# A change to a kernel

A Trainium2 kernel in Tile for eight cores. Each change is traced through the code before it is run; then its result is given, and at the end why.

## The inputs

From the reference program:

~~~python
kernel_name = 'mk_prb_d1_jaxref_r4_faa65b'
~~~

The reference program's inputs, by name, type and shape, before any split over the cores:

~~~text
L0_attn_x: bfloat16 [16, 512, 256]
L0_attn_Wq: bfloat16 [512, 256]
L0_attn_Wkv_down: bfloat16 [64, 256]
L0_attn_Wk_up: bfloat16 [512, 64]
L0_attn_Wv_up: bfloat16 [512, 64]
L0_attn_Wo: bfloat16 [256, 512]
L0_ffn_w_gate: bfloat16 [704, 256]
L0_ffn_w_up: bfloat16 [704, 256]
L0_ffn_w_down: bfloat16 [256, 704]
~~~

## The kernel

This version passes the check below.

~~~python
import concourse.bass as bass
from concourse import mybir
from concourse.kernels.custom_comms.mesh import tile_mesh_allgather_device
from concourse.libnrt import PhysicalAddress, get_dma_mask_from_physical, logical_to_physical_core_id
F32 = mybir.dt.float32
F16 = mybir.dt.float16
BF = mybir.dt.bfloat16
I32 = mybir.dt.int32
U16 = mybir.dt.uint16
A = mybir.AluOpType
AF = mybir.ActivationFunctionType
X = mybir.AxisListType.X
ALL = ("core_a", "core_b", "hbm")
GROUPS = [list(range(8))]
NT = 8
NH = 16
LEAD = 4
MAGIC = 1.5 * 2.0**22
NORM_ON_ACT = range(0, NH, 2)
def input_shard_spec():
    return {
        "L0_attn_x": (ALL, None, None),
        "L0_ffn_w_gate": (("core_a", "core_b"), "hbm"),
        "L0_ffn_w_up": (("core_a", "core_b"), "hbm"),
        "L0_ffn_w_down": (ALL, None),
    }
def gather_on_rank0(tc, cc, recv, out, mine):
    for arm in tc.SwitchCoreId([mybir.EngineType.Pool]):
        me = arm.logical % 8
        phys = [logical_to_physical_core_id(arm.logical - me + r, arm.node_id_4, trn_type="TRN2") for r in range(8)]
        masks = [get_dma_mask_from_physical(p, phys[0]) for p in phys]
        to = PhysicalAddress.from_phys(phys[0])
        cc.remote_dma(out[:, me], mine, remote_sem=recv, pid=to.pnc, routing_id=to.rid, dma_engine_mask=masks[me])
        if me == 0:
            cc.wait_inc(recv, sum(m.bit_count() for m in masks), acquire=[out])
def v16(ap):
    return ap.rearrange("p (b j) -> p b j", j=16)
def ajb(ap):
    return ap.rearrange("p (a j b) -> p a j b", a=4, j=16)
def bc(ap):
    return ap.rearrange("p (a b) -> p a b", a=4)[:, :, None, :].to_broadcast([128, 4, 16, 11])
def fp4_grid(nc, pool, P, F, y, y3, out, scale_bc, tag):
    e = pool.tile([P, F], F32, name="e_" + tag, bufs=2 if tag == "x" else 1)
    nc.vector.tensor_scalar(e[:].bitcast(I32), y.bitcast(I32), 0x7F800000, None, A.bitwise_and)
    nc.vector.tensor_scalar(e[:], e[:], 1.0, MAGIC, A.max, A.mult)
    nc.gpsimd.tensor_tensor(y, y, e[:], A.add)
    nc.gpsimd.tensor_tensor(y, y, e[:], A.subtract)
    nc.gpsimd.tensor_tensor(out, y3, scale_bc, A.mult)
def kernel(tc, ins, outs):
    nc = tc.nc
    out = outs[0]
    x = ins["L0_attn_x"]
    with (
        tc.sbuf_pool(name="const", bufs=1) as cp,
        tc.sbuf_pool(name="work", bufs=2) as wp,
        tc.sbuf_pool(name="pexp", bufs=3) as ep,
        tc.psum_pool(name="psA", bufs=2) as pA,
        tc.psum_pool(name="psB", bufs=3) as pB,
        tc.psum_pool(name="psC", bufs=3) as pC,
        tc.manual_schedule(engines={mybir.EngineType.PE}),
    ):
        xb = cp.tile([128, NT, 256], BF, name="xb")
        xf = x[:, :, :].rearrange("b (t p) d -> p (b t) d", p=128)
        nc.sync.dma_start(out=xb[:, 0:2, :], in_=xf[:, 0:2, :])
        nc.scalar.dma_start(out=xb[:, 2:4, :], in_=xf[:, 2:4, :])
        wkv = cp.tile([64, 256], BF, name="wkv")
        nc.scalar.dma_start(out=wkv[:], in_=ins["L0_attn_Wkv_down"][:, :])
        wk = cp.tile([128, 4, 64], BF, name="wk")
        nc.scalar.dma_start(out=wk[:], in_=ins["L0_attn_Wk_up"][:, :].rearrange("(k p) m -> p k m", p=128))
        wq = cp.tile([128, 4, 256], BF, name="wq")
        nc.scalar.dma_start(out=wq[:], in_=ins["L0_attn_Wq"][:, :].rearrange("(k p) m -> p k m", p=128))
        for i in range(2, 4):
            nc.sync.dma_start(out=xb[:, 2 * i : 2 * i + 2, :], in_=xf[:, 2 * i : 2 * i + 2, :])
        wgu = cp.tile([88, 4, 128], BF, name="wgu")
        nc.sync.dma_start(out=wgu[:, 0:2, :], in_=ins["L0_ffn_w_gate"][:, :].rearrange("(h p) c -> p h c", p=88))
        nc.sync.dma_start(out=wgu[:, 2:4, :], in_=ins["L0_ffn_w_up"][:, :].rearrange("(h p) c -> p h c", p=88))
        wd = cp.tile([32, 704], BF, name="wd")
        nc.sync.dma_start(out=wd[:], in_=ins["L0_ffn_w_down"][:, :])
        wv = cp.tile([128, 4, 64], BF, name="wv")
        nc.sync.dma_start(out=wv[:], in_=ins["L0_attn_Wv_up"][:, :].rearrange("(k p) m -> p k m", p=128))
        wo = cp.tile([128, 2, 512], BF, name="wo")
        nc.sync.dma_start(out=wo[:], in_=ins["L0_attn_Wo"][:, :].rearrange("(k p) m -> p k m", p=128))
        warm = cp.tile([128, 512], BF, name="warm")
        nc.vector.memset(warm[:], 0.0)
        mhalf = cp.tile([128, 4], F32, name="mhalf")
        nc.vector.memset(mhalf[:], -0.5)
        idf = cp.tile([128, 128], F32, name="idf")
        nc.gpsimd.memset(idf[:], 0.0)
        nc.gpsimd.affine_select(
            out=idf[:], in_=idf[:], compare_op=A.not_equal, fill=1.0, base=0,
            pattern=[[-1, 128]], channel_multiplier=1,
        )
        idh = cp.tile([128, 128], F16, name="idh")
        nc.vector.tensor_copy(idh[:], idf[:])
        idb = cp.tile([128, 128], BF, name="idb")
        nc.vector.tensor_copy(idb[:], idf[:])
        LT = [cp.tile([128, 1024], F16, name=f"LT{i}") for i in range(2)]
        QA = [cp.tile([128, 8, 512], F16, name=f"QA{i}") for i in range(2)]
        LR = [slice(0, 64), slice(64, 128)]
        ZR = [slice(64, 128), slice(0, 64)]
        OR = [slice(64, 65), slice(0, 1)]
        for i in range(2):
            eng = (nc.vector, nc.gpsimd)[i]
            eng.memset(LT[i][ZR[i], :], 0.0)
            eng.memset(LT[i][OR[i], :], -1.0)
            for g in (0, 4):
                eng.memset(QA[i][ZR[i], g : g + 4, :], 0.0)
        Ln = cp.tile([128, NT, 65], F16, name="Ln")
        nc.gpsimd.memset(Ln[:, :, 64:65], 1.0)
        def warm_up(n):
            for _ in range(n):
                pwm = pB.tile([128, 512], F32, name="pwm", tag="B")
                nc.tensor.matmul(pwm[:], warm[:, 0:128], warm[:], start=True, stop=True)
        st = cp.tile([128, NT, 6], F32, name="st")
        mv = cp.tile([128, NT, 2], F32, name="mv")
        rstd = cp.tile([128, NT], F32, name="rstd")
        nmean = cp.tile([128, NT], F32, name="nmean")
        xn = cp.tile([128, NT, 256], F16, name="xn")
        xn32 = cp.tile([128, NT, 256], F32, name="xn32")
        xnT = cp.tile([128, 2, 1024], F16, name="xnT")
        def layernorm(hb):
            ts = range(4 * hb, 4 * hb + 4)
            sl = slice(4 * hb, 4 * hb + 4)
            for t in ts:
                nc.vector.bn_stats(st[:, t, :], xb[:, t, :])
                nc.vector.bn_aggr(mv[:, t, :], st[:, t, :])
            nc.vector.tensor_scalar(rstd[:, sl], mv[:, sl, 1], 1e-5, None, A.add)
            nc.gpsimd.tensor_tensor(rstd[:, sl], rstd[:, sl], mhalf[:], A.pow)
            nc.vector.scalar_tensor_tensor(nmean[:, sl], mv[:, sl, 0], -1.0, rstd[:, sl], A.mult, A.mult)
            for t in ts:
                nc.vector.tensor_scalar(xn[:, t, :], xb[:, t, :], mv[:, t, 0:1], rstd[:, t : t + 1], A.subtract, A.mult)
            for k in range(2):
                pt = pC.tile([128, 4, 128], F16, name="pt", tag="C")
                for t in ts:
                    nc.tensor.transpose(pt[:, t - 4 * hb, :], xn[:, t, k * 128 : k * 128 + 128], idh[:])
                nc.scalar.copy(xnT[:, k, hb * 512 : hb * 512 + 512], pt[:].rearrange("p a b -> p (a b)"))
        wkvT = cp.tile([128, 2, 128], F16, name="wkvT")
        Mw = cp.tile([128, 2, 4, 128], F16, name="Mw")
        def weights_qk():
            pw = pC.tile([128, 2, 64], BF, name="pw", tag="C")
            for k in range(2):
                nc.tensor.transpose(pw[:, k, :], wkv[:, k * 128 : k * 128 + 128], idb[0:64, 0:64])
            nc.scalar.copy(wkvT[:, :, 0:64], pw[:])
            nc.scalar.copy(wkvT[:, :, 64:128], pw[:])
            for par in range(2):
                pm = pA.tile([128, 2, 4, 64], F32, name="pm", tag="A")
                for mt in range(2):
                    for pr in range(4):
                        nc.tensor.matmul(
                            pm[:, mt, pr, :],
                            wq[64 * par : 64 * par + 64, pr, mt * 128 : mt * 128 + 128],
                            wk[64 * par : 64 * par + 64, pr, :],
                            start=True, stop=True,
                        )
                nc.scalar.mul(Mw[:, :, :, 64 * par : 64 * par + 64], pm[:], 0.125)
        def latents(b):
            tk = slice(b * 512, b * 512 + 512)
            pl = pA.tile([128, 512], F32, name="pl", tag="A")
            for k in range(2):
                nc.tensor.matmul(pl[:], wkvT[:, k, :], xnT[:, k, tk], start=(k == 0), stop=(k == 1))
            nc.vector.tensor_copy(LT[0][0:64, tk], pl[0:64, :])
            nc.scalar.copy(LT[1][64:128, tk], pl[64:128, :])
        def latents_n(b):
            pn = pA.tile([128, 4, 64], F32, name="pn", tag="A")
            for t in range(4):
                for k in range(2):
                    nc.tensor.matmul(
                        pn[:, t, :], xnT[:, k, (4 * b + t) * 128 : (4 * b + t + 1) * 128], wkvT[:, k, 0:64],
                        start=(k == 0), stop=(k == 1),
                    )
            nc.scalar.copy(Ln[:, 4 * b : 4 * b + 4, 0:64], pn[:])
        def queries(g):
            b, pr = divmod(g, 4)
            pq = pA.tile([128, 512], F32, name="pq", tag="A")
            for k in range(2):
                nc.tensor.matmul(
                    pq[:], Mw[:, k, pr, :], xnT[:, k, b * 512 : b * 512 + 512], start=(k == 0), stop=(k == 1)
                )
            nc.scalar.copy(QA[0][0:64, g, :], pq[0:64, :])
            nc.scalar.copy(QA[1][64:128, g, :], pq[64:128, :])
        def quant_w(w3, P, NB, tag):
            F = NB * 16
            am = wp.tile([P, NB], F32, name="am_" + tag)
            nc.vector.tensor_reduce(am[:], w3, X, A.max, apply_absolute_value=True)
            nc.vector.tensor_scalar(am[:], am[:], 1.0 / 6.0, 1e-12, A.mult, A.max)
            iv = wp.tile([P, NB], F32, name="iv_" + tag)
            nc.vector.reciprocal(iv[:], am[:])
            nc.vector.tensor_scalar(iv[:], iv[:], 1.0 - 2.0**-22, None, A.mult)
            y = wp.tile([P, F], F32, name="y_" + tag, bufs=1)
            nc.gpsimd.tensor_tensor(v16(y[:]), w3, iv[:, :, None].to_broadcast([P, NB, 16]), A.mult)
            return y, am
        wguq = cp.tile([88, 4, 128], F16, name="wguq")
        wdq = cp.tile([32, 704], F16, name="wdq")
        wsend = cp.tile([128, 544], F16, name="wsend")
        wall = cp.tile([128, 8, 544], F16, name="wall")
        def quant_weights():
            nc.gpsimd.memset(wsend[64:128, 512:544], 0.0)
            fl = "p a b -> p (a b)"
            y, am = quant_w(v16(wgu[:].rearrange(fl)), 88, 32, "gu")
            fp4_grid(
                nc, wp, 88, 512, y[:], v16(y[:]), v16(wguq[:].rearrange(fl)), am[:, :, None].to_broadcast([88, 32, 16]), "gu"
            )
            y, am = quant_w(v16(wd[:]), 32, 44, "d")
            fp4_grid(
                nc, wp, 32, 704, y[:], y[:].rearrange("p (a b j) -> p a b j", a=4, j=16),
                wdq[:].rearrange("p (a j b) -> p a b j", a=4, j=16),
                am[:].rearrange("p (a b) -> p a b", a=4)[:, :, :, None].to_broadcast([32, 4, 11, 16]), "d",
            )
        def send_weights():
            pg = pC.tile([128, 4, 88], F16, name="pg", tag="C")
            for i in range(4):
                nc.tensor.transpose(pg[:, i, :], wguq[:, i, :], idh[0:88, 0:88])
            nc.vector.tensor_copy(
                wsend[:, 0:352].rearrange("p (m j b) -> p m j b", m=2, j=16),
                pg[:].rearrange("p a b -> p (a b)").rearrange("p (m b j) -> p m j b", m=2, j=16),
            )
            pd = pC.tile([128, 6, 32], F16, name="pd", tag="C")
            for c in range(6):
                n = 128 if c < 5 else 64
                nc.tensor.transpose(pd[0:n, c, :], wdq[:, c * 128 : c * 128 + n], idh[0:32, 0:32])
            ds = wsend[:, 352:544].rearrange("p (c o) -> p c o", c=6)
            nc.vector.tensor_copy(ds[:, 0:5, :], pd[:, 0:5, :])
            nc.vector.tensor_copy(ds[0:64, 5, :], pd[0:64, 5, :])
            tile_mesh_allgather_device(tc, wall[:], wsend[:], "R p f -> S p R f", replica_groups=GROUPS)
        wak = wall[:].rearrange("p (a k) n -> p a k n", k=2)
        def w_up(m, k, hf):
            return wak[:, 2 * hf : 2 * hf + 2, k, 176 * m : 176 * m + 176]
        def w_down(c, n):
            return wall[0:n, :, 352 + 32 * c : 384 + 32 * c]
        woT = cp.tile([128, 4, 256], BF, name="woT")
        BT = cp.tile([128, 4, 256], F16, name="BT")
        def weights_vo(step):
            if step == 0:
                pwo = pC.tile([128, 4, 256], BF, name="pwo", tag="C")
                for dt_ in range(4):
                    for ot in range(2):
                        nc.tensor.transpose(
                            pwo[:, dt_, ot * 128 : ot * 128 + 128], wo[:, ot, dt_ * 128 : dt_ * 128 + 128], idb[:]
                        )
                nc.scalar.copy(woT[:], pwo[:])
                return
            half = step - 1
            pb = pC.tile([128, 2, 256], F32, name="pb", tag="C")
            for par in range(2):
                ps = slice(64 * par, 64 * par + 64)
                for i in range(2):
                    pr = 2 * half + i
                    nc.tensor.matmul(pb[ps, i, :], wv[ps, pr, :], woT[ps, pr, :], start=True, stop=True)
            nc.scalar.copy(BT[:, 2 * half : 2 * half + 2, :], pb[:])
        xq = cp.tile([128, NT, 256], F16, name="xq")
        xqT = cp.tile([128, 2, 1024], F16, name="xqT")
        def normal_x(t2):
            for t in (t2, t2 + 1):
                nc.scalar.activation(
                    xn32[:, t, :], xb[:, t, :], AF.Identity, bias=nmean[:, t : t + 1], scale=rstd[:, t : t + 1]
                )
        def quant_x(t2):
            fl = "p t (b j) -> p (t b) j"
            d3 = xn32[:, t2 : t2 + 2, :].rearrange(fl, j=16)
            am = wp.tile([128, 32], F32, name="am_x")
            nc.vector.tensor_reduce(am[:], d3, X, A.max, apply_absolute_value=True)
            nc.vector.tensor_scalar(am[:], am[:], 1.0 / 6.0, 1e-12, A.mult, A.max)
            iv = wp.tile([128, 32], F32, name="iv_x")
            nc.vector.reciprocal(iv[:], am[:])
            y = wp.tile([128, 512], F32, name="y_x")
            nc.gpsimd.tensor_tensor(v16(y[:]), d3, iv[:, :, None].to_broadcast([128, 32, 16]), A.mult)
            fp4_grid(
                nc, wp, 128, 512, y[:], v16(y[:]), xq[:, t2 : t2 + 2, :].rearrange(fl, j=16),
                am[:, :, None].to_broadcast([128, 32, 16]), "x",
            )
        def xq_transpose(t2):
            px = pC.tile([128, 2, 2, 128], F16, name="px", tag="C")
            for i in range(2):
                for k in range(2):
                    nc.tensor.transpose(px[:, k, i, :], xq[:, t2 + i, k * 128 : k * 128 + 128], idh[:])
            nc.scalar.copy(xqT[:, :, t2 * 128 : t2 * 128 + 256], px[:].rearrange("p k t c -> p k (t c)"))
        On = cp.tile([128, NT, 512], F16, name="On")
        OT = cp.tile([128, 4, 1024], F16, name="OT")
        mcs, PTs, pos_ = {}, {}, {}
        def head(h):
            g, par = divmod(h, 2)
            return g, par, g // 4, g % 4
        def s_max(h, qt):
            g, par, b, pr = head(h)
            if par == 0 and qt == 0:
                mcs[g] = wp.tile([128, 2, 4], F16, name="mc", bufs=3)
            ps = pB.tile([128, 512], F32, name="ps", tag="B")
            nc.tensor.matmul(
                ps[:], QA[par][:, g, qt:512:4], LT[par][:, b * 512 : b * 512 + 512],
                start=True, stop=True,
            )
            nc.vector.tensor_reduce(mcs[g][:, par, qt : qt + 1], ps[:], X, A.max)
            if qt == 3:
                nc.sync.dma_start(out=QA[par][OR[par], g, :], in_=mcs[g][:, par, :])
        def scores(h, kt):
            g, par, b, pr = head(h)
            if kt == 0:
                PTs[h] = ep.tile([128, 4, 512], F16, name="PT")
            sT = pA.tile([128, 512], F32, name="sT", tag="A")
            ks = slice((4 * b + kt) * 128, (4 * b + kt) * 128 + 128)
            nc.tensor.matmul(sT[:], LT[par][:, ks], QA[par][:, g, :], start=True, stop=True)
            nc.scalar.activation(PTs[h][:, kt, :], sT[:], AF.Exp)
        def av(h, qt):
            g, par, b, pr = head(h)
            if qt == 0:
                pos_[h] = pC.tile([128, 4, 65], F32, name="po", tag="C")
            for kt in range(4):
                nc.tensor.matmul(
                    pos_[h][:, qt, :], PTs[h][:, kt, qt * 128 : qt * 128 + 128], Ln[:, 4 * b + kt, :],
                    start=(kt == 0), stop=(kt == 3),
                )
            if qt == 3:
                po = pos_[h]
                rl = wp.tile([128, 4], F32, name="rl")
                nc.vector.reciprocal(rl[:], po[:, :, 64])
                hh = 2 * pr + par
                if h in NORM_ON_ACT:
                    for q in range(4):
                        nc.scalar.mul(On[:, 4 * b + q, hh * 64 : hh * 64 + 64], po[:, q, 0:64], rl[:, q : q + 1])
                else:
                    nc.vector.tensor_tensor(
                        On[:, 4 * b : 4 * b + 4, hh * 64 : hh * 64 + 64], po[:, :, 0:64],
                        rl[:, :, None].to_broadcast([128, 4, 64]), A.mult,
                    )
        def o_transpose(g):
            b, pr = divmod(g, 4)
            pot = pC.tile([128, 4, 128], F16, name="pot", tag="C")
            for qt in range(4):
                nc.tensor.transpose(pot[:, qt, :], On[:, 4 * b + qt, pr * 128 : pr * 128 + 128], idh[:])
            nc.scalar.copy(OT[:, pr, b * 512 : b * 512 + 512], pot[:].rearrange("p a b -> p (a b)"))
        def scores2(s, i):
            qh, h = s // 8, 8 + s % 8
            g, par, b, pr = head(h)
            if i == 0:
                PTs[NH + s] = ep.tile([128, 4, 256], F16, name="PT2")
            sT = pA.tile([128, 2, 256], F32, name="sT2", tag="A")
            for k in range(2):
                ks = slice((4 + 2 * i + k) * 128, (4 + 2 * i + k) * 128 + 128)
                nc.tensor.matmul(
                    sT[:, k, :], LT[par][:, ks], QA[par][:, g, 256 * qh : 256 * qh + 256], start=True, stop=True
                )
            nc.scalar.activation(PTs[NH + s][:, 2 * i : 2 * i + 2, :], sT[:], AF.Exp)
        def av2(s, i):
            qh, hh_ = s // 8, s % 8
            if i == 0:
                pos_[NH + s] = pC.tile([128, 2, 65], F32, name="po2", tag="C")
            po = pos_[NH + s]
            for kt in range(4):
                nc.tensor.matmul(
                    po[:, i, :], PTs[NH + s][:, kt, i * 128 : i * 128 + 128], Ln[:, 4 + kt, :],
                    start=(kt == 0), stop=(kt == 3),
                )
            if i == 1:
                rl = wp.tile([128, 2], F32, name="rl2")
                nc.vector.reciprocal(rl[:], po[:, :, 64])
                t0 = 4 + 2 * qh
                if s % 2 == 0:
                    for q in range(2):
                        nc.scalar.mul(On[:, t0 + q, hh_ * 64 : hh_ * 64 + 64], po[:, q, 0:64], rl[:, q : q + 1])
                else:
                    nc.vector.tensor_tensor(
                        On[:, t0 : t0 + 2, hh_ * 64 : hh_ * 64 + 64], po[:, :, 0:64],
                        rl[:, :, None].to_broadcast([128, 2, 64]), A.mult,
                    )
        def o_transpose2(pr, qh):
            t0 = 4 + 2 * qh
            pot = pC.tile([128, 2, 128], F16, name="pot2", tag="C")
            for q in range(2):
                nc.tensor.transpose(pot[:, q, :], On[:, t0 + q, pr * 128 : pr * 128 + 128], idh[:])
            nc.scalar.copy(OT[:, pr, t0 * 128 : t0 * 128 + 256], pot[:].rearrange("p a b -> p (a b)"))
        hh = cp.tile([128, NT, 704], F16, name="hh")
        mine = cp.tile([128, NT, 256], BF, name="mine")
        acc = cp.tile([128, 2, 256], F32, name="acc")
        hqs, hqTs = {}, {}
        def ffn_up(t, hf):
            pgu = []
            for m, pool, tag in ((0, pA, "A"), (1, pC, "C")):
                p2 = pool.tile([128, 2, 176], F32, name="p2" + tag, tag=tag)
                for k in range(2):
                    nc.tensor.matmul(
                        p2[:], xqT[:, k, t * 128 : t * 128 + 128], w_up(m, k, hf), start=(k == 0), stop=(k == 1)
                    )
                pgu.append(p2)
            sg = wp.tile([128, 2, 176], F32, name="sg", bufs=3)
            nc.scalar.activation(sg[:], pgu[0][:], AF.Silu)
            nc.vector.scalar_tensor_tensor(
                hh[:, t, 352 * hf : 352 * hf + 352].rearrange("p (a n) -> p a n", a=2),
                sg[:], 2.0**-7, pgu[1][:], A.mult, A.mult,
            )
        def ffn_quant(t):
            h = hh[:, t, :]
            hm = wp.tile([128, 44], F32, name="hm", bufs=3)
            nc.vector.tensor_reduce(hm[:], h.rearrange("p (a j b) -> p a b j", a=4, j=16), X, A.max, apply_absolute_value=True)
            nc.vector.tensor_scalar(hm[:], hm[:], 2.0**21 / 6.0, 1e-12 * 2.0**14, A.mult, A.max)
            hi = wp.tile([128, 44], F32, name="hi", bufs=3)
            nc.vector.reciprocal(hi[:], hm[:])
            hi16 = wp.tile([128, 44], F16, name="hi16", bufs=3)
            nc.vector.tensor_scalar(hi16[:], hi[:], 128.0, 60000.0, A.mult, A.min)
            yh = wp.tile([128, 704], F16, name="yh", bufs=3)
            nc.vector.tensor_tensor(ajb(yh[:]), ajb(h), bc(hi16[:]), A.mult)
            yu = yh[:].bitcast(U16)
            nc.vector.tensor_scalar(yu, yu, 255, None, A.add)
            nc.vector.tensor_scalar(yu, yu, 0xFE00, None, A.bitwise_and)
            hq = wp.tile([128, 704], BF, name="hq", bufs=3)
            nc.gpsimd.tensor_tensor(ajb(hq[:]), ajb(yh[:]), bc(hm[:]), A.mult)
            hqs[t] = hq
        def hq_transpose(t):
            hq = hqs.pop(t)
            pht = pC.tile([128, 6, 128], BF, name="pht", tag="C")
            for c in range(6):
                n = 128 if c < 5 else 64
                nc.tensor.transpose(pht[0:n, c, :], hq[:, c * 128 : c * 128 + n], idb[:])
            hqT = wp.tile([128, 6, 128], BF, name="hqT", bufs=3)
            nc.scalar.copy(hqT[:, 0:5, :], pht[:, 0:5, :])
            nc.scalar.copy(hqT[0:64, 5, :], pht[0:64, 5, :])
            hqTs[t] = hqT
        def ffn_down(t, prs):
            hqT = hqTs.pop(t)
            pf = pC.tile([128, 256], F32, name="pf", tag="C")
            nc.tensor.matmul(pf[:], idb[:], xb[:, t, :], start=True, stop=False)
            for pr in prs:
                nc.tensor.matmul(pf[:], OT[:, pr, t * 128 : t * 128 + 128], BT[:, pr, :], start=False, stop=False)
            pf3 = pf[:].rearrange("p (r o) -> p r o", r=8)
            for c in range(6):
                n = 128 if c < 5 else 64
                nc.tensor.matmul(pf3, hqT[0:n, c, :], w_down(c, n), start=False, stop=(c == 5))
            if len(prs) == 4:
                nc.scalar.copy(mine[:, t, :], pf[:])
            else:
                nc.scalar.copy(acc[:, t - 6, :], pf[:])
        def attn_out(t, prs):
            pf = pC.tile([128, 256], F32, name="pf2", tag="C")
            for pr in prs:
                nc.tensor.matmul(
                    pf[:], OT[:, pr, t * 128 : t * 128 + 128], BT[:, pr, :], start=(pr == prs[0]), stop=(pr == prs[-1])
                )
            nc.vector.tensor_tensor(mine[:, t, :], pf[:], acc[:, t - 6, :], A.add)
        of = out[:, :, :].rearrange("(r b) (t p) d -> p r b t d", r=8, p=128)
        CH = ((0, 2), (2, 2), (4, 2), (6, 1), (7, 1))
        evs = {t0: cp.tile([128, 8, n, 256], BF, name=f"every{t0}") for t0, n in CH}
        def clear_out():
            for e in evs.values():
                nc.gpsimd.memset(e[:].bitcast(F32), 0.0)
        def send_out(i):
            t0, n = CH[i]
            gather_on_rank0(tc, cc, cc.sems[i], evs[t0][:], mine[:, t0 : t0 + n, :])
            for t in range(n):
                nc.sync.dma_start(out=of[:, :, t0 // 4, t0 % 4 + t, :], in_=evs[t0][:, :, t, :])
        def slot(h, fill=()):
            fill = list(fill)
            for i in range(4):
                if h < 8:
                    scores(h, i)
                for hm in lead.get(h, []):
                    s_max(hm, i)
                if h >= 1:
                    av(h - 1, i)
                if i == 1 and h % 2 == 1 and h >= 3:
                    o_transpose((h - 3) // 2)
                if i < len(fill):
                    fill[i]()
            for f in fill[4:]:
                f()
        def hslot(s, fill=()):
            fill = list(fill)
            for i in range(2):
                if s < 16:
                    scores2(s, i)
                if s < 4:
                    s_max(14 + s // 2, 2 * (s % 2) + i)
                if s >= 1:
                    av2(s - 1, i)
                if s >= 3 and s % 2 == 1 and i == 0:
                    o_transpose2((s - 3) // 2 % 4, (s - 3) // 8)
                if i < len(fill):
                    fill[i]()
            for f in fill[2:]:
                f()
        warm_up(14)
        weights_qk()
        layernorm(0)
        latents(0)
        queries(0)
        for qt in range(4):
            s_max(0, qt)
        queries(1)
        for qt in range(4):
            s_max(1, qt)
        latents_n(0)
        quant_weights()
        queries(2)
        for qt in range(4):
            s_max(2, qt)
        layernorm(1)
        queries(3)
        for qt in range(4):
            s_max(3, qt)
        latents(1)
        latents_n(1)
        lead = {h: [h + 4] for h in range(8)}
        L = lambda f, *a: (lambda: f(*a))
        slot(0, [L(queries, 4), L(send_weights), L(normal_x, 0), L(quant_x, 0)])
        slot(1, [L(queries, 5), L(normal_x, 2), L(quant_x, 2)])
        slot(2, [L(queries, 6), L(weights_vo, 0)])
        slot(3, [L(weights_vo, 1), L(queries, 7), L(normal_x, 4), L(quant_x, 4), L(weights_vo, 2)])
        slot(4, [L(xq_transpose, 0), L(normal_x, 6), L(quant_x, 6)])
        slot(5, [L(xq_transpose, 2)])
        slot(6, [L(xq_transpose, 4)])
        slot(7, [L(xq_transpose, 6)])
        clear_out()
        for t in range(NT):
            for hf in range(2):
                ffn_up(t, hf)
            if t < 4:
                av(7, t)
            if t == 6:
                o_transpose(3)
            s_max(12 + t // 4, t % 4)
        ffn_quant(0)
        D = lambda t, n=4: L(ffn_down, t, range(n))
        T = lambda t: L(hq_transpose, t)
        Q = lambda t: L(ffn_quant, t)
        W = lambda i: L(send_out, i)
        with tc.collective(replica_groups=GROUPS, shared_outs=[e[:] for e in evs.values()], sems=len(CH)) as cc:
            hslot(0)
            hslot(1, [Q(1)])
            hslot(2, [T(0)])
            hslot(3, [Q(2), D(0)])
            hslot(4, [T(1)])
            hslot(5, [Q(3), D(1), W(0)])
            hslot(6, [Q(4), T(2)])
            hslot(7, [D(2)])
            hslot(8, [T(3), Q(5)])
            hslot(9, [T(4), D(3), Q(6), W(1)])
            hslot(10, [D(4), Q(7)])
            hslot(11, [T(5)])
            hslot(12, [D(5), T(6), W(2)])
            hslot(13, [D(6, 1)])
            hslot(14, [T(7)])
            hslot(15, [D(7, 2)])
            hslot(16)
            o_transpose2(3, 1)
            attn_out(6, range(1, 4))
            send_out(3)
            attn_out(7, range(2, 4))
            send_out(4)
~~~

## The check

Each version is built for the chip and then run in the instruction-level simulator with its race detector on. The run must end, and the outputs must be finite and agree with the reference within bounds. A version can fail by a data race, a semaphore race, a deadlock, NaN or inf, wrong values, a read of memory that it has not written, or a refusal by the build. The simulator fills memory that was never written with NaN and refuses most reads of bytes that still belong to an earlier tile. Tile gives a tile its slot at its first write; tiles of one tag take their slots in the order in which the code first writes them, while other ready work may be reordered; a deadlock over slots is found when the kernel is built.

## Change 1, to the kernel above

~~~diff
--- before.py
+++ after.py
@@ -14,7 +14,7 @@
 GROUPS = [list(range(8))]
 NT = 8
 NH = 16
-LEAD = 4
+LEAD = 3
 MAGIC = 1.5 * 2.0**22
 NORM_ON_ACT = range(0, NH, 2)
 def input_shard_spec():
@@ -121,6 +121,7 @@
         def layernorm(hb):
             ts = range(4 * hb, 4 * hb + 4)
             sl = slice(4 * hb, 4 * hb + 4)
+            sl = slice(4 * hb, 4 * hb + 4)
             for t in ts:
                 nc.vector.bn_stats(st[:, t, :], xb[:, t, :])
                 nc.vector.bn_aggr(mv[:, t, :], st[:, t, :])
@@ -129,6 +130,8 @@
             nc.vector.scalar_tensor_tensor(nmean[:, sl], mv[:, sl, 0], -1.0, rstd[:, sl], A.mult, A.mult)
             for t in ts:
                 nc.vector.tensor_scalar(xn[:, t, :], xb[:, t, :], mv[:, t, 0:1], rstd[:, t : t + 1], A.subtract, A.mult)
+        def xn_transpose(hb):
+            ts = range(4 * hb, 4 * hb + 4)
             for k in range(2):
                 pt = pC.tile([128, 4, 128], F16, name="pt", tag="C")
                 for t in ts:
@@ -171,7 +174,7 @@
             nc.scalar.copy(Ln[:, 4 * b : 4 * b + 4, 0:64], pn[:])
         def queries(g):
             b, pr = divmod(g, 4)
-            pq = pA.tile([128, 512], F32, name="pq", tag="A")
+            pq = pC.tile([128, 512], F32, name="pq", tag="C")
             for k in range(2):
                 nc.tensor.matmul(
                     pq[:], Mw[:, k, pr, :], xnT[:, k, b * 512 : b * 512 + 512], start=(k == 0), stop=(k == 1)
@@ -225,8 +228,8 @@
         wak = wall[:].rearrange("p (a k) n -> p a k n", k=2)
         def w_up(m, k, hf):
             return wak[:, 2 * hf : 2 * hf + 2, k, 176 * m : 176 * m + 176]
-        def w_down(c, n):
-            return wall[0:n, :, 352 + 32 * c : 384 + 32 * c]
+        def w_down(c):
+            return wall[:, :, 352 + 32 * c : 384 + 32 * c]
         woT = cp.tile([128, 4, 256], BF, name="woT")
         BT = cp.tile([128, 4, 256], F16, name="BT")
         def weights_vo(step):
@@ -333,7 +336,8 @@
             g, par, b, pr = head(h)
             if i == 0:
                 PTs[NH + s] = ep.tile([128, 4, 256], F16, name="PT2")
-            sT = pA.tile([128, 2, 256], F32, name="sT2", tag="A")
+            pool, tag = (pA, "A") if s < 6 or i == 0 else (pB, "B")
+            sT = pool.tile([128, 2, 256], F32, name="sT2", tag=tag)
             for k in range(2):
                 ks = slice((4 + 2 * i + k) * 128, (4 + 2 * i + k) * 128 + 128)
                 nc.tensor.matmul(
@@ -371,7 +375,10 @@
         hh = cp.tile([128, NT, 704], F16, name="hh")
         mine = cp.tile([128, NT, 256], BF, name="mine")
         acc = cp.tile([128, 2, 256], F32, name="acc")
-        hqs, hqTs = {}, {}
+        hqT_s = {}
+        hq_s = [cp.tile([128, 768], BF, name=f"hq{i}") for i in range(3)]
+        for i in range(3):
+            nc.gpsimd.memset(hq_s[i][:, 704:768], 0.0)
         def ffn_up(t, hf):
             pgu = []
             for m, pool, tag in ((0, pA, "A"), (1, pC, "C")):
@@ -401,29 +408,26 @@
             yu = yh[:].bitcast(U16)
             nc.vector.tensor_scalar(yu, yu, 255, None, A.add)
             nc.vector.tensor_scalar(yu, yu, 0xFE00, None, A.bitwise_and)
-            hq = wp.tile([128, 704], BF, name="hq", bufs=3)
-            nc.gpsimd.tensor_tensor(ajb(hq[:]), ajb(yh[:]), bc(hm[:]), A.mult)
-            hqs[t] = hq
+            nc.gpsimd.tensor_tensor(ajb(hq_s[t % 3][:, 0:704]), ajb(yh[:]), bc(hm[:]), A.mult)
         def hq_transpose(t):
-            hq = hqs.pop(t)
             pht = pC.tile([128, 6, 128], BF, name="pht", tag="C")
             for c in range(6):
-                n = 128 if c < 5 else 64
-                nc.tensor.transpose(pht[0:n, c, :], hq[:, c * 128 : c * 128 + n], idb[:])
-            hqT = wp.tile([128, 6, 128], BF, name="hqT", bufs=3)
-            nc.scalar.copy(hqT[:, 0:5, :], pht[:, 0:5, :])
-            nc.scalar.copy(hqT[0:64, 5, :], pht[0:64, 5, :])
-            hqTs[t] = hqT
+                nc.tensor.transpose(pht[:, c, :], hq_s[t % 3][:, c * 128 : c * 128 + 128], idb[:])
+            hqT = wp.tile([128, 6, 128], BF, name="hqT")
+            if t < 4:
+                nc.scalar.copy(hqT[:], pht[:])
+            else:
+                nc.vector.tensor_copy(hqT[:], pht[:])
+            hqT_s[t] = hqT
         def ffn_down(t, prs):
-            hqT = hqTs.pop(t)
+            hqT = hqT_s.pop(t)
             pf = pC.tile([128, 256], F32, name="pf", tag="C")
             nc.tensor.matmul(pf[:], idb[:], xb[:, t, :], start=True, stop=False)
             for pr in prs:
                 nc.tensor.matmul(pf[:], OT[:, pr, t * 128 : t * 128 + 128], BT[:, pr, :], start=False, stop=False)
             pf3 = pf[:].rearrange("p (r o) -> p r o", r=8)
             for c in range(6):
-                n = 128 if c < 5 else 64
-                nc.tensor.matmul(pf3, hqT[0:n, c, :], w_down(c, n), start=False, stop=(c == 5))
+                nc.tensor.matmul(pf3, hqT[:, c, :], w_down(c), start=False, stop=(c == 5))
             if len(prs) == 4:
                 nc.scalar.copy(mine[:, t, :], pf[:])
             else:
@@ -446,101 +450,93 @@
             gather_on_rank0(tc, cc, cc.sems[i], evs[t0][:], mine[:, t0 : t0 + n, :])
             for t in range(n):
                 nc.sync.dma_start(out=of[:, :, t0 // 4, t0 % 4 + t, :], in_=evs[t0][:, :, t, :])
-        def slot(h, fill=()):
-            fill = list(fill)
-            for i in range(4):
-                if h < 8:
-                    scores(h, i)
-                for hm in lead.get(h, []):
-                    s_max(hm, i)
-                if h >= 1:
-                    av(h - 1, i)
-                if i == 1 and h % 2 == 1 and h >= 3:
-                    o_transpose((h - 3) // 2)
-                if i < len(fill):
-                    fill[i]()
-            for f in fill[4:]:
-                f()
-        def hslot(s, fill=()):
-            fill = list(fill)
-            for i in range(2):
-                if s < 16:
-                    scores2(s, i)
-                if s < 4:
-                    s_max(14 + s // 2, 2 * (s % 2) + i)
-                if s >= 1:
-                    av2(s - 1, i)
-                if s >= 3 and s % 2 == 1 and i == 0:
-                    o_transpose2((s - 3) // 2 % 4, (s - 3) // 8)
-                if i < len(fill):
-                    fill[i]()
-            for f in fill[2:]:
-                f()
+        due, clock = [], [0]
+        def later(n, f, *a):
+            due.append((clock[0] + n, f, a))
+        def tick():
+            now = [d for d in due if d[0] <= clock[0]]
+            due[:] = [d for d in due if d[0] > clock[0]]
+            for _, f, a in now:
+                f(*a)
+            clock[0] += 1
+        def head_av(h, qt):
+            av(h, qt)
+            if qt == 3 and h % 2 == 1:
+                later(4, o_transpose, h // 2)
+        def unit_av(s, i):
+            av2(s, i)
+            if i == 1 and s % 2 == 1:
+                later(4 if s < 15 else 1, o_transpose2, s % 8 // 2, s // 8)
         warm_up(14)
         weights_qk()
         layernorm(0)
+        xn_transpose(0)
         latents(0)
         queries(0)
-        for qt in range(4):
-            s_max(0, qt)
+        maxes = [(h, qt) for h in range(NH) for qt in range(4)]
+        def next_max(n=1):
+            for _ in range(n):
+                if maxes:
+                    s_max(*maxes.pop(0))
+        next_max(4)
         queries(1)
-        for qt in range(4):
-            s_max(1, qt)
         latents_n(0)
-        quant_weights()
-        queries(2)
-        for qt in range(4):
-            s_max(2, qt)
+        next_max(4)
+        for n in range(LEAD - 2):
+            if n % 2 == 0:
+                queries(2 + n // 2)
+            next_max(4)
         layernorm(1)
-        queries(3)
-        for qt in range(4):
-            s_max(3, qt)
-        latents(1)
-        latents_n(1)
-        lead = {h: [h + 4] for h in range(8)}
-        L = lambda f, *a: (lambda: f(*a))
-        slot(0, [L(queries, 4), L(send_weights), L(normal_x, 0), L(quant_x, 0)])
-        slot(1, [L(queries, 5), L(normal_x, 2), L(quant_x, 2)])
-        slot(2, [L(queries, 6), L(weights_vo, 0)])
-        slot(3, [L(weights_vo, 1), L(queries, 7), L(normal_x, 4), L(quant_x, 4), L(weights_vo, 2)])
-        slot(4, [L(xq_transpose, 0), L(normal_x, 6), L(quant_x, 6)])
-        slot(5, [L(xq_transpose, 2)])
-        slot(6, [L(xq_transpose, 4)])
-        slot(7, [L(xq_transpose, 6)])
+        later(0, queries, 2 + (LEAD - 1) // 2)
+        if LEAD < 4:
+            later(7, queries, 3)
+        later(1, quant_weights)
+        later(5, xn_transpose, 1)
+        later(9, latents, 1)
+        later(10, latents_n, 1)
+        for n in range(4):
+            later(12 + 4 * n, queries, 4 + n)
+            later((10, 13, 17, 21)[n], normal_x, 2 * n)
+            later((10, 13, 17, 21)[n], quant_x, 2 * n)
+            later(20 + 4 * n, xq_transpose, 2 * n)
+        later(11, send_weights)
+        for n in range(3):
+            later((14, 18, 19)[n], weights_vo, n)
+        for h in range(8):
+            for i in range(4):
+                scores(h, i)
+                next_max()
+                if i == 3:
+                    for qt in range(4):
+                        later(2 + qt, head_av, h, qt)
+                tick()
         clear_out()
         for t in range(NT):
             for hf in range(2):
                 ffn_up(t, hf)
-            if t < 4:
-                av(7, t)
-            if t == 6:
-                o_transpose(3)
-            s_max(12 + t // 4, t % 4)
-        ffn_quant(0)
-        D = lambda t, n=4: L(ffn_down, t, range(n))
-        T = lambda t: L(hq_transpose, t)
-        Q = lambda t: L(ffn_quant, t)
-        W = lambda i: L(send_out, i)
+                if hf == 1:
+                    next_max()
+                tick()
+        base = clock[0]
         with tc.collective(replica_groups=GROUPS, shared_outs=[e[:] for e in evs.values()], sems=len(CH)) as cc:
-            hslot(0)
-            hslot(1, [Q(1)])
-            hslot(2, [T(0)])
-            hslot(3, [Q(2), D(0)])
-            hslot(4, [T(1)])
-            hslot(5, [Q(3), D(1), W(0)])
-            hslot(6, [Q(4), T(2)])
-            hslot(7, [D(2)])
-            hslot(8, [T(3), Q(5)])
-            hslot(9, [T(4), D(3), Q(6), W(1)])
-            hslot(10, [D(4), Q(7)])
-            hslot(11, [T(5)])
-            hslot(12, [D(5), T(6), W(2)])
-            hslot(13, [D(6, 1)])
-            hslot(14, [T(7)])
-            hslot(15, [D(7, 2)])
-            hslot(16)
-            o_transpose2(3, 1)
-            attn_out(6, range(1, 4))
-            send_out(3)
-            attn_out(7, range(2, 4))
-            send_out(4)
+            for t in range(NT):
+                q = max(0, 3 * t - 2)
+                later(q, ffn_quant, t)
+                later(q + 6, hq_transpose, t)
+                d = (9, 12, 15, 18, 22, 23, 26, 30)[t]
+                later(d, ffn_down, t, range((4, 4, 4, 4, 4, 4, 1, 2)[t]))
+                if t in (1, 3, 5):
+                    later(d + 1, send_out, t // 2)
+            for s in range(16):
+                for i in range(2):
+                    scores2(s, i)
+                    next_max(1 if s >= 4 else 2)
+                    if i == 1:
+                        for q in range(2):
+                            later(2 + q, unit_av, s, q)
+                    tick()
+            while due:
+                tick()
+            for t in (6, 7):
+                attn_out(t, range(1 if t == 6 else 2, 4))
+                send_out(t - 3)
~~~

### Trace

1. The diff in order.
- `LEAD` goes from 4 to 3, and a duplicate `sl` line appears.
- `layernorm` loses its transposes to `xn_transpose`.
- `queries` takes `pq` from `pC` instead of `pA`.
- `w_down(c)` reads all 128 partitions of `wall`.
- `scores2` takes its i=1 tile from `pB` for s >= 6.
- `hq` becomes three fixed tiles `hq_s` of 768 columns, with 704:768 set to zero.
- `hqT` drops from 3 buffers to 2, is copied whole, and goes by DVE from t=4.
- The slot helpers become a `due` list with `later` and `tick`, and all call times are rewritten.

2. Tick semantics. `now = [d for d in due if d[0] <= clock[0]]` keeps insertion order, since nothing sorts. `clock[0] += 1` comes after the calls, so a `later` made inside a call counts from the current tick. An entry of delay n >= 1 added during a tick runs on a later tick.

3. First part, maxes. Before the h loop, `next_max(4)` runs three times (the middle loop has `range(1)`), so heads 0, 1 and 2 are done. At clock c the next entry is number 12+c, which is head 3+c//4.
- c=0 takes head 3 (g=1, `queries(1)` is done).
- c=4 takes head 4 (g=2, `queries(2)` is done).
- c=12 takes head 6 (g=3, run at tick 0).
- c=20 takes head 8 (g=4, run at tick 12; `latents(1)` is at 9).
- c=28 takes head 10 (g=5, tick 16).

After 32 ticks 44 entries are gone. The FFN loop takes 8 more, through head 12 (g=6, tick 20). Heads 13 to 15 follow in s=0..2, with `queries(7)` at tick 24. Each `scores(h)` follows its own max.

4. `queries(3)` is issued twice, at tick 0 by `2 + (LEAD - 1) // 2` = 3 and at tick 7 by `if LEAD < 4`. Does the second write damage anything? It rewrites `QA[0][0:64, 3]` and `QA[1][64:128, 3]` with the same values. The max rows, 64 and 0 in `OR`, lie outside both ranges, so only time is lost.

5. `xn_transpose(1)` at tick 5 precedes `latents(1)` at 9, `latents_n(1)` at 10 and `queries(4)` at 12. `quant_weights` is at 1 and `send_weights` at 11. `quant_x(2n)` is at 10, 13, 17 and 21, each inserted after its `normal_x`. `xq_transpose` runs at 20, 24, 28 and 32. `ffn_up(0, 0)` runs at c=32 and `ffn_up(6, 0)` at 44, so `xqT` is ready for both.

6. PSUM slots. `head_av(h, qt)` runs at 4h+5..4h+8, so one `po` is open in `C` and two slots remain for the tiles that open and close inside one function, `pq` among them. Slots come from a free pool, so an open `po` does not block rotation. `pB` in `scores2` starts at s=6, when `maxes` is empty. No cycle over slots appears.

7. `PT` buffers. `PT(h)` opens at 4h and is last read at 4h+8, so three are live at 4h+8 and the fourth opens at 4h+12. `PT2(s)` opens at 2s and is last read at 2s+4; again three are live. Three buffers suffice.

8. The widened chunk 5. `hq_s[i][:, 704:768]` is memset, so transposing 640:768 gives zeros in rows 64:128. On the other side `wsend[64:128, 512:544]` is memset in `quant_weights`, and c=5 reads columns 512:544. Both operands are finite, 0 times 0. `nc.vector.tensor_copy(hqT[:], pht[:])` reads bf16 from PSUM, which the Trainium skill's PSUM page allows VectorE at any dtype at element alignment.

9. Times relative to the collective's start. `q` is 0, 1, 4, 7, 10, 13, 16, 19. `hq_transpose` is at 6, 7, 10, 13, 16, 19, 22, 25. `ffn_down` is at 9, 12, 15, 18, 22, 23, 26, 30. With two `hqT` buffers, T(t+2) is safe after D(t): 9 then 10, 12 then 13, 15 then 16, 18 then 19, 23 then 25. At 22, D(4) was inserted before T(6), so it runs first. `hq_s[t % 3]` is rewritten by Q(t+3) at 7, 10, 13, 16 and 19, after T(t) at 6, 7, 10, 13 and 16.

10. Is `OT` written before each `ffn_down`? For t < 4 it reads columns 0:512. `o_transpose(3)` runs at absolute tick 40 (`head_av(7, 3)` at 36, plus 4), before the collective at 48. That closes the first four.

11. For t=4, `ffn_down(4, range(4))` reads `OT[:, pr, 512:640]` for pr 0..3. The only writer of columns 512 and up is `o_transpose2`. `unit_av(s, 1)` is due at (2s+1)+3 = 2s+4, and for odd s < 15 it adds `later(4, o_transpose2, ...)`, so the transpose is due at 2s+8. s=1 gives 10, s=3 gives 14, s=5 gives 18, and s=7 (pr=3, qh=0) gives 22.

12. Tick 22 therefore holds both `ffn_down(4)` and `o_transpose2(3, 0)`. The first was appended in `for t in range(NT)` before the s loop, the second at tick 18. By step 2 `ffn_down(4)` is called first. Its matmul on `OT[:, 3, 512:640]` precedes, in program order, the `nc.scalar.copy(OT[:, pr, t0 * 128 : ...])` that fills it. Tile orders dependencies by code order, so the read does not wait for that write; the copy waits for the read instead. The PE schedule is manual as well, so the transpose that feeds the copy also comes later.

13. Could those bytes hold something else? `OT` is a `bufs=1` tile of `const`, with no memset, and `o_transpose` covers only columns 0:512. They are unwritten and so NaN in the simulator.

14. The same pattern recurs. `ffn_down(6, range(1))` at 26 meets `o_transpose2(0, 1)` (s=9, 26), and `ffn_down(7, range(2))` at 30 meets `o_transpose2(1, 1)` (s=11, 30). `ffn_down(5)` at 23 comes after 22 and is sound. The last transpose, for s=15, is drained by `while due` before `attn_out`.

15. Weighing. Steps 3 to 9 close. Steps 11 to 13 give a certain fault on every schedule: PE multiplies `OT[:, 3, 512:640]` before any write. It should show as a read of never-written memory, whose NaN would otherwise flow through `pf` into `mine`. The forecast is G, with E as the other name the same fault could take.

Verdict before the run: it reads memory that it has not written, or goes out of bounds (chance of passing: 4 in 100).

### Result

The version read memory that it had not written, or went out of bounds.

~~~text
concourse.bass_interp.WorkerFailure: Worker process crashed during simulation: 1 (exit code 1), 2 (exit code 1), 3 (exit code 1), 4 (exit code 1), 6 (exit code 1), 7 (exit code 1), 8 (exit code 1)
Worker 1 raised RuntimeError: Attempt to read data for sbuf tensor OT_179 (id: 42) accessed memory that's uninitialized
(The other workers' errors are in this exception's `raised`, and on stderr.)
~~~

## Trying a fix

Steps 12 and 14 of the trace found this fault: tensor `OT_179`, the "uninitialized" one in Worker 1's error, is `OT`. The message prints no columns, so the first of the three bad reads is likely that of `ffn_down(4)`. Each transpose has to precede its reader.

~~~diff
--- before.py
+++ after.py
@@ -467,5 +467,5 @@
             av2(s, i)
             if i == 1 and s % 2 == 1:
-                later(4 if s < 15 else 1, o_transpose2, s % 8 // 2, s // 8)
+                later(3 if s < 15 else 1, o_transpose2, s % 8 // 2, s // 8)
         warm_up(14)
         weights_qk()
~~~

Odd s below 15 now transposes at 2s+7, so ticks 21, 25 and 29 precede the reads at 22, 26 and 30. Both `On` columns are complete by 2s+4. `ffn_down(4)` keeps its place before `hq_transpose(6)`, so two `hqT` buffers still suffice. One `po2` is open in `C`, as before. The remaining risk is a fault hidden by this read, or a changed slot order; both seem small. Chance of passing: 90 in 100.

The patched version passed the check.

The pass confirms that the three tied reads now follow their writes; the patched version was not run on a chip. The patch cures the fault. It gives up one of the four ticks between `unit_av(s, 1)` and its transpose for all seven odd `s` below 15, though only 7, 9 and 11 were tied. The second `queries(3)` and the repeated `sl` line remain to be tidied; neither was the fault.

## Why change 1 failed

The rule that decides the case is that Tile derives dependencies from code order: a read written before the write that should fill it does not wait for that write. It comes from Tile, and the tie comes from `tick`, which keeps insertion order.

Before the change the slots kept these lines apart: `hslot(9)`, `hslot(11)` and `hslot(13)` made the three transposes, and `D(4)`, `D(6, 1)` and `D(7, 2)` came in slots 10, 13 and 15. A chip would be harmed: by the printed order PE would use whatever SBUF held there (not run).

The trace in hindsight. The forecast of the run was right. Steps 11 and 12 decided it, with step 13 ruling out earlier contents, and their counts hold when recounted. The further ties in step 14 are real by the same count; the failing run stopped without showing them, and the patched version removes them with transposes at 25 and 29 against reads at 26 and 30. The result settles the choice that step 15 left open: the simulator refused the read itself rather than letting NaN through.

To carry over. When fixed call slots are replaced by a delay list, compute the tick of each producer and consumer. The producer must be called first: at an earlier tick, or, where they tie, from the entry inserted first, since Tile takes the order of the calls as the dependency order.
